# Four conditioned transformer layers over a batch of four sequences

A Trainium2 kernel in raw Bass, and a series of changes to it. Each change is traced through the code, then its result is given.

The kernel runs phases in a fixed order: conditioning vectors, then attention, normalisation and MLP or expert steps for four layers, with most phases looped over the four batches. Each `Step` gives one instruction stream per engine, and each counted instruction or matmul group raises `k.done` of its engine, so a step derives its waits from the counts in `at`. The residual `x`, the scratch tiles `k.hN` and `k.t1` and the eight PSUM banks stay for the whole run, while weights are loaded into `W` and `k.WM` in turn. `start_wait` orders a step behind earlier ones, and semaphores such as `l_w` and `l_m` order readers behind the weight loads. The sync queue stores each batch of `x` when layer 3's DVE count for that batch is reached.

## The inputs

The reference program's inputs, by name, type and shape:

~~~text
x: float32 [4, 512, 512]
cond_2048: float32 [4, 512]
pos_BxS: int32 [4, 512]
mask_1x1xSxS_ff0: float32 [1, 1, 512, 512]
L0_cond_W_ada: float32 [1024, 512]
L0_cond_b_ada: float32 [1024]
L0_cond_Wq: float32 [512, 512]
L0_cond_Wkd: float32 [128, 512]
L0_cond_Wku: float32 [128, 128]
L0_cond_Wvu: float32 [128, 128]
L0_cond_Wo: float32 [512, 512]
L1_cond_ln1_w: float32 [512]
L1_cond_ln1_tw: float32 [512, 512]
L1_cond_ln2_w: float32 [512]
L1_cond_ln2_tw: float32 [512, 512]
L1_cond_Wq: float32 [512, 512]
L1_cond_Wk: float32 [64, 512]
L1_cond_Wv: float32 [64, 512]
L1_cond_Wo: float32 [512, 512]
L1_cond_Wg: float32 [2048, 512]
L1_cond_Wu: float32 [2048, 512]
L1_cond_Wd: float32 [512, 2048]
L2_cond_Wqkv: float32 [1536, 512]
L2_cond_q_bias: float32 [512]
L2_cond_v_bias: float32 [512]
L2_cond_scale_mul_log: float32 [1, 16, 1, 1]
L2_cond_Wproj: float32 [512, 512]
L2_cond_bproj: float32 [512]
L2_cond_Wada: float32 [3072, 512]
L2_cond_bada: float32 [3072]
L2_cond_Wfc1: float32 [2048, 512]
L2_cond_bfc1: float32 [2048]
L2_cond_Wfc2: float32 [512, 2048]
L2_cond_bfc2: float32 [512]
L3_cond_W1: float32 [8, 64, 256]
L3_cond_b1: float32 [8, 256]
L3_cond_W2: float32 [8, 256, 64]
L3_cond_b2: float32 [8, 64]
L3_cond_emb_W: float32 [512, 1024]
L3_cond_emb_b: float32 [1024]
L3_cond_ln_g: float32 [512]
L3_cond_ln_b: float32 [512]
L3_cond_out_W: float32 [512, 512]
L3_cond_out_b: float32 [512]
~~~

## The kernel

This version passes the check below. Parts that the changes do not touch are left out, as marked.

~~~python
from contextlib import ExitStack
import numpy as np
import concourse.bass as bass
from concourse import mybir
F32 = mybir.dt.float32
F32R = mybir.dt.float32r
I32 = mybir.dt.int32
ALU = mybir.AluOpType
ACT = mybir.ActivationFunctionType
AX_X = mybir.AxisListType.X
P = 128
B, T, D = 4, 512, 512
C = D // P
TT = T // P
HID = 2048
HC = 256
NCH = HID // HC
EXP, LAT, FFN = 8, 64, 256
ET = EXP * FFN // P
NAMES = ("pe", "act", "dve", "pool")
class Step:
    n = {}
    def pe(self, k, e, b, at): pass
    def act(self, k, e, b, at): pass
    def dve(self, k, e, b, at): pass
    def pool(self, k, e, b, at): pass
def start_wait(k, e, at, *names, but=()):
    for name in names:
        n = at[name] - (but[1] if but and but[0] == name else 0)
        if n > 0:
            e.wait_ge(k.done[name], n)
class Norm(Step):
    def __init__(s, src, A, Bias, eps, rms=False, func=None, pair=None, extra=None, early=True):
        s.but = ("dve", C - 1) if early else ()
        s.src, s.A, s.Bias, s.eps, s.rms, s.pair, s.extra = src, A, Bias, eps, rms, pair, extra
        s.func = func or ACT.Identity
        s.m = 0 if rms else 1
        s.n = {"pe": 1 + s.m, "dve": s.m * C + 1 + C + (C if pair else 0),
               "act": C + 1 + s.m * C + (C if pair else 0) + (C if extra else 0)}
    def centred(s, k, b, c):
        return s.src(b, c) if s.rms else k.hN[:, c, :]
    def pe(s, k, e, b, at):
        start_wait(k, e, at, "act", "dve", "pool", but=s.but)
        if not s.rms:
            for c in range(C):
                mm = e.matmul(k.bank(0), k.ones[:], s.src(b, c), start=c == 0, stop=c == C - 1)
            mm.then_inc(k.done["pe"], 1)
        start_wait(k, e, at, "dve")
        for c in range(C):
            e.wait_ge(k.done["act"], at["act"] + c + 1)
            mm = e.matmul(k.bank(1), k.ones[:], k.t1[:, c, :], start=c == 0, stop=c == C - 1)
        mm.then_inc(k.done["pe"], 1)
    def dve(s, k, e, b, at):
        start_wait(k, e, at, "act", "dve", "pe", "pool")
        n = s.m * C
        if not s.rms:
            e.wait_ge(k.done["pe"], at["pe"] + 1)
            for c in range(C):
                e.tensor_tensor(k.hN[:, c, :], s.src(b, c), k.bank(0), ALU.subtract)\
                    .then_inc(k.done["dve"], 1)
        e.wait_ge(k.done["act"], at["act"] + C + 1)
        e.reciprocal(k.rstd, k.sd).then_inc(k.done["dve"], 1)
        e.wait_ge(k.done["dve"], at["dve"] + n + 1)
        for c in range(C):
            e.scalar_tensor_tensor(out=k.hN[:, c, :], in0=s.centred(k, b, c), scalar=s.A(b, c),
                                   in1=k.rstd, op0=ALU.mult, op1=ALU.mult)\
                .then_inc(k.done["dve"], 1)
        if s.pair:
            for c in range(C):
                e.wait_ge(k.done["act"], at["act"] + C + 1 + s.m * C + c + 1)
                high = s.pair[0](b, c).bitcast(F32)
                e.tensor_tensor(s.pair[1](b, c), k.hN[:, c, :], high, ALU.subtract)\
                    .then_inc(k.done["dve"], 1)
    def act(s, k, e, b, at):
        start_wait(k, e, at, "act", "dve", "pe", "pool", but=s.but)
        for c in range(C):
            if not s.rms:
                e.wait_ge(k.done["dve"], at["dve"] + c + 1)
            e.activation(k.t1[:, c, :], s.centred(k, b, c), ACT.Square).then_inc(k.done["act"], 1)
        e.wait_ge(k.done["pe"], at["pe"] + s.n["pe"])
        e.activation(k.sd, k.bank(1), ACT.Sqrt, bias=s.eps, scale=1.0)\
            .then_inc(k.done["act"], 1)
        if not s.rms:
            for c in range(C):
                e.wait_ge(k.done["dve"], at["dve"] + C + 1 + c + 1)
                e.activation(k.hN[:, c, :], k.hN[:, c, :], s.func, bias=s.Bias(b, c), scale=1.0)\
                    .then_inc(k.done["act"], 1)
        if s.pair:
            for c in range(C):
                if s.rms:
                    e.wait_ge(k.done["dve"], at["dve"] + 1 + c + 1)
                else:
                    e.wait_ge(k.done["act"], at["act"] + C + 1 + c + 1)
                e.activation(s.pair[0](b, c), k.hN[:, c, :], ACT.Copy).then_inc(k.done["act"], 1)
        if s.extra is not None:
            e.wait_ge(k.done["dve"], at["dve"] + s.m * C + 1 + C)
            for c in range(C):
                e.activation(s.src(b, c), s.src(b, c), ACT.Identity, bias=s.extra(b, c), scale=1.0)\
                    .then_inc(k.done["act"], 1)
class Linear(Step):
    def __init__(s, groups, mats, put_act, put_dve, width=T, only=None, load=None, ready=None):
        s.groups, s.mats, s.put_act, s.put_dve = groups, mats, put_act, put_dve
        s.widths = width if isinstance(width, list) else [width] * groups
        s.only = only if isinstance(only, list) else [only] * groups
        s.load, s.ready = load, ready
        to_act = [s.by(g) == "act" for g in range(groups)]
        s.n = {"pe": groups, "act": sum(to_act), "dve": groups - sum(to_act)}
    def by(s, g):
        return s.only[g] or ("act" if g % 2 == 0 else "dve")
    def count(s, g):
        return sum(s.by(i) == s.by(g) for i in range(g + 1))
    def pe(s, k, e, b, at):
        if s.ready:
            start_wait(k, e, at, "act", "dve", "pool", but=(s.ready[0], s.ready[1] + C - 1))
        else:
            start_wait(k, e, at, "act", "dve", "pool")
        if s.load is not None:
            e.wait_ge(*s.load)
        for g in range(s.groups):
            if g >= 4:
                f = g - 4
                e.wait_ge(k.done[s.by(f)], at[s.by(f)] + s.count(f))
            mats = s.mats(b, g)
            for i, (lhsT, rhs) in enumerate(mats):
                if s.ready and g == 0:
                    e.wait_ge(k.done[s.ready[0]], at[s.ready[0]] - s.ready[1] - (C - 1 - i))
                mm = e.matmul(k.bank(g % 4)[:, 0:s.widths[g]], lhsT, rhs,
                              start=i == 0, stop=i == len(mats) - 1)
            mm.then_inc(k.done["pe"], 1)
    def act(s, k, e, b, at):
        if s.n["act"]:
            start_wait(k, e, at, "act", "dve", "pe", "pool")
        for g in range(s.groups):
            if s.by(g) == "act":
                e.wait_ge(k.done["pe"], at["pe"] + g + 1)
                s.put_act(e, b, g, k.bank(g % 4)[:, 0:s.widths[g]]).then_inc(k.done["act"], 1)
    def dve(s, k, e, b, at):
        if s.n["dve"]:
            start_wait(k, e, at, "act", "dve", "pe", "pool")
        for g in range(s.groups):
            if s.by(g) == "dve":
                e.wait_ge(k.done["pe"], at["pe"] + g + 1)
                s.put_dve(e, b, g, k.bank(g % 4)[:, 0:s.widths[g]]).then_inc(k.done["dve"], 1)
def joined(*parts, only=None, load=None, ready=None):
    where = [(p, g) for p in parts for g in range(p.groups)]
    def pick(name):
# ... lines 147 to 152 left out
    return Linear(len(where), pick("mats"), pick("act"), pick("dve"), [p.widths[g] for p, g in where],
                  only=only, load=load, ready=ready)
class Angles(Step):
    def __init__(s, beside):
        s.beside = beside
# ... lines 158 to 161 left out
    MAGIC = 12582912.0
    TOP = 3.1415925
    def dve(s, k, e, b, at):
        start_wait(k, e, {n: at[n] - s.beside.n.get(n, 0) for n in at}, "act", "dve", "pe", "pool")
        done = [0]
        def inc(ins):
            done[0] += 1
            ins.then_inc(k.done["dve"], 1)
            e.wait_ge(k.done["dve"], at["dve"] + done[0])
        e.wait_ge(k.l_pos, 16)
        ang, kk, r = k.Pb[:, 0, :], k.Pb[:, 1, :], k.scratch[:, 2, :]
        inc(e.tensor_copy(kk, k.pos[:, bass.ds(b, 1), :].rearrange("p o t -> p (o t)")))
        inc(e.tensor_scalar(ang, kk, k.freq[:, 0:1], None, ALU.mult))
        for src, parts, out in ((ang, (s.C1, s.C2, s.C3), k.sint), (r, (s.C1, s.C2), k.cost)):
            inc(e.tensor_scalar(kk, src, 1 / (2 * np.pi), s.MAGIC, ALU.mult, ALU.add))
            inc(e.tensor_scalar(kk, kk, s.MAGIC, None, ALU.subtract))
            for part in parts:
                inc(e.scalar_tensor_tensor(out=r, in0=kk, scalar=-part, in1=src, op0=ALU.mult, op1=ALU.add))
                src = r
            inc(e.tensor_scalar(out, r, s.TOP, -s.TOP, ALU.min, ALU.max))
            if out is k.sint:
                inc(e.tensor_scalar(r, r, float(np.pi / 2), None, ALU.add))
        assert done[0] == s.n["dve"], done
    def act(s, k, e, b, at):
        start_wait(k, e, at, "act", "dve", "pe", "pool")
        e.wait_ge(k.done["dve"], at["dve"] + s.n["dve"])
        e.activation(k.sinr[:], k.sint, ACT.Sin).then_inc(k.done["act"], 1)
        e.activation(k.cosr[:], k.cost, ACT.Sin).then_inc(k.done["act"], 1)
# ... lines 190 to 224 left out
    def pe(s, k, e, b, at):
        start_wait(k, e, at, "act", "dve", "pool")
        for g in range(s.count):
            if g >= 4:
                s.wait(k, e, at, "mult", g - 4)
            e.matmul(k.bank(g % 4), s.perm, s.parts[g][0], start=True, stop=True).then_inc(k.done["pe"], 1)
    def pool(s, k, e, b, at):
        start_wait(k, e, at, "act", "dve", "pe", "pool")
        for g in range(s.count):
            z = s.parts[g][0]
            s.wait(k, e, at, "perm", g)
            e.tensor_tensor(z, z, s.cos, ALU.mult).then_inc(k.done["pool"], 1)
    def act(s, k, e, b, at):
        start_wait(k, e, at, "act", "dve", "pe", "pool")
        for _, name in s.orders["act"]:
            if name in range(s.count):
                s.wait(k, e, at, "add", name)
            s.high(k, e, at, name).then_inc(k.done["act"], 1)
    def dve(s, k, e, b, at):
        start_wait(k, e, at, "act", "dve", "pe", "pool")
        for kind, g in s.orders["dve"]:
            if kind == "mult":
                s.wait(k, e, at, "perm", g)
                if g >= 4:
                    s.wait(k, e, at, "add", g - 4)
                ins = e.tensor_tensor(k.ropet[:, g % 4, :], k.bank(g % 4), s.sin, ALU.mult)
            elif kind == "add":
                s.wait(k, e, at, "mult", g)
                s.wait(k, e, at, "cos", g)
                z = s.parts[g][0]
                ins = e.tensor_tensor(z, z, k.ropet[:, g % 4, :], ALU.add)
            else:
                ins = s.low(k, e, at, g)
            ins.then_inc(k.done["dve"], 1)
class QKNorm(SplitTiles):
# ... lines 260 to 280 left out
    def pe(s, k, e, b, at):
        start_wait(k, e, at, "act", "dve", "pool")
        for kind, index in s.orders["pe"]:
            if kind == "sum":
                for c in range(C):
                    s.wait(k, e, at, "square", (index, c))
                    mm = e.matmul(k.bank(index), k.strip[:, 4 * (C - 1 - c):4 * (C - 1 - c) + P],
                                  (k.scratch, k.hN)[index][:, c, :], start=c == 0, stop=c == C - 1)
            else:
                w, c = index
                s.wait(k, e, at, "inverse", w)
                if w:
                    s.wait(k, e, at, "scale", (0, c))
                mm = e.matmul(k.bank(2 + c), k.sinr[:, c * P:(c + 1) * P], k.Pb[:, w, :], start=True, stop=True)
            mm.then_inc(k.done["pe"], 1)
    def act(s, k, e, b, at):
        start_wait(k, e, at, "act", "dve", "pe", "pool")
        for kind, index in s.orders["act"]:
            if kind == "square":
                w, c = index
                ins = e.activation((k.scratch, k.hN)[w][:, c, :], k.R[:, w, c, :], ACT.Square)
            elif kind == "high":
                if index in s.scaled:
                    s.wait(k, e, at, "scale", index)
                ins = s.high(k, e, at, index)
            else:
                s.wait(k, e, at, "sum", index)
                ins = e.activation(k.Pb[:, index, :], k.bank(index), ACT.Sqrt)
            ins.then_inc(k.done["act"], 1)
    def dve(s, k, e, b, at):
        start_wait(k, e, at, "act", "dve", "pe", "pool")
        for kind, index in s.orders["dve"]:
            if kind == "guard":
                s.wait(k, e, at, "root", index)
                ins = e.tensor_scalar(k.Pb[:, index, :], k.Pb[:, index, :], 1e-12, None, ALU.max)
            elif kind == "inverse":
                s.wait(k, e, at, "guard", index)
                ins = e.reciprocal(k.Pb[:, index, :], k.Pb[:, index, :])
            elif kind == "low":
                ins = s.low(k, e, at, index)
            else:
                w, c = index
                s.wait(k, e, at, "spread", index)
                z = k.R[:, w, c, :]
                ins = e.scalar_tensor_tensor(out=z, in0=z, scalar=1.0 if w else k.smul[:, c:c + 1],
                                             in1=k.bank(2 + c), op0=ALU.mult, op1=ALU.mult)
            ins.then_inc(k.done["dve"], 1)
def three(wh, wl, xh, xl):
    return [(wh, xh), (wh, xl), (wl, xh)]
class Attention(Ordered):
    PARTS = 3
# ... lines 332 to 394 left out
    def pe(s, k, e, b, at):
        start_wait(k, e, at, "act", "dve", "pool")
        for kind, u in s.orders["pe"]:
# ... lines 398 to 417 left out
            else:
                h, part = u
                if part == 0:
                    s.wait(k, e, at, "pad v", (h, 1))
                    s.wait(k, e, at, "copy low", h * TT + TT - 1)
                    if h % s.per == 0 and h >= s.per:
                        s.wait(k, e, at, "outcopy", h // s.per - 1)
                mats = []
                for j in range(TT):
# ... lines 427 to 468 left out
    def act(s, k, e, b, at):
        start_wait(k, e, at, "act", "dve", "pe", "pool")
        for kind, u in s.orders["act"]:
            h, i = divmod(u, TT)
            if kind == "exp":
                s.wait(k, e, at, "max", u)
                dst = k.hN[:, u % C, 0:s.width(u)]
                if not s.biased and u >= C:
                    s.wait(k, e, at, "low", u - C)
                ins = e.activation(dst, dst if s.biased else s.S(k, u)[:, 0:s.width(u)], ACT.Exp, bias=k.nmax[:, u:u + 1],
                                   scale=-1.0 if s.biased else 1.0, accum_out=k.sums[:, u:u + 1])
            elif kind.startswith("copy"):
                p = int(kind == "copy low")
                s.wait(k, e, at, ("turn high", "turn low")[p], u)
                if h >= 2:
                    s.wait(k, e, at, "values", (h - 2, s.PARTS - 1))
                ins = e.activation(k.PT[p][:, h % 2, 0:s.tiles_of(i), i * P:(i + 1) * P],
                                   s.turned(k, u, p).rearrange("p (j q) -> p j q", q=P), ACT.Copy)
            else:
                s.wait(k, e, at, "values", ((u + 1) * s.per - 1, s.PARTS - 1))
                ins = e.activation(k.t1[:, u, :], k.bank(6), ACT.Copy)
            ins.then_inc(k.done["act"], 1)
class Mlp(Ordered):
# ... lines 492 to 550 left out
    def act(s, k, e, b, at):
        start_wait(k, e, at, "act", "dve", "pe", "pool")
        for kind, (st, t) in s.orders["act"]:
            if kind == "act":
                s.wait(k, e, at, "up", (st, t, 0))
                if st >= 2:
                    s.wait(k, e, at, "hidden low", (st - 2, t))
                if s.gated:
                    if st >= 1:
                        s.wait(k, e, at, "gate", (st - 1, t))
                    ins = e.activation(k.t1[:, t, :], k.bank(2 * t), ACT.Silu)
                else:
                    ins = e.activation(k.hN[:, 2 * (st % 2) + t, :], k.bank(t), ACT.Gelu_apprx_tanh,
                                       bias=s.hbias[:, 2 * (st // B) + t:2 * (st // B) + t + 1], scale=1.0)
            else:
                s.wait(k, e, at, "gate" if s.gated else "act", (st, t))
                if st >= 2:
                    s.wait(k, e, at, "down", (st - 2, C - 1))
                ins = e.activation(k.hidH[:, st % 2, t, :], k.hN[:, 2 * (st % 2) + t, :], ACT.Copy)
            ins.then_inc(k.done["act"], 1)
    def dve(s, k, e, b, at):
        start_wait(k, e, at, "act", "dve", "pe", "pool")
        for kind, index in s.orders["dve"]:
            if kind == "high":
                sem, value = s.loaded(index)
                e.wait_ge(sem, value)
                s.split_free(k, e, at, index)
                j, p = divmod(index, len(s.pieces))
# ... lines 579 to 612 left out
def conditioned_stack(nc, a, out):
    ctx = ExitStack()
    with ctx:
        def sb(name, shape, dt=F32):
            return ctx.enter_context(nc.sbuf_tensor("sb_" + name, shape, dt))
        def sem(name):
            return ctx.enter_context(nc.semaphore(name))
        k = Kit()
        psum = ctx.enter_context(nc.psum_tensor("banks", [P, 8, 512], F32))
        k.bank = lambda i: psum[:, i, :]
        x = sb("x", [P, C, B, T])
        k.hN = sb("hN", [P, C, T])
        k.t1 = sb("t1", [P, C, T])
        k.Pb = sb("Pb", [P, 2, T])
# ... lines 627 to 642 left out
        ADA = 48
# ... lines 644 to 649 left out
        def over(scope, name, shape, dt=F32):
            return scope.enter_context(nc.sbuf_tensor("sb_" + name, shape, dt))
        with ExitStack() as inner:
            hide = over(inner, "experts", [P, ET, T])
        with ExitStack() as attention_scope:
            with ExitStack() as inner:
                k.Pr = [over(inner, f"Pr{i}", [P, 2, T], F32R) for i in range(2)]
                k.Qz = [over(inner, f"Qz{i}", [P, 2, T], F32R) for i in range(2)]
# ... lines 658 to 660 left out
            k.K = [over(attention_scope, f"K{i}", [P, C, T], F32R) for i in range(2)]
            with ExitStack() as inner:
                over(inner, "W_used", [P, 8192])
                Vz2 = [over(inner, f"Vz{i}", [P, 2, TT, P], F32R) for i in range(2)]
            W = over(attention_scope, "W", [P, 10240])
            k.bias = over(attention_scope, "bias", [P, TT, T])
            with ExitStack() as inner:
                k.scratch = over(inner, "scratch", [P, 4, T])
            k.PT = [over(attention_scope, f"PT{i}", [P, 2, TT, T], F32R) for i in range(2)]
        with ExitStack() as scope:
            Hs = [over(scope, f"H{i}", [P, C, B, T], F32R) for i in range(2)]
            k.Wsplit = [over(scope, f"Ws{i}", [P, 2, 3072], F32R) for i in range(2)]
            k.hidH = over(scope, "hidH", [P, 2, 2, T], F32R)
            k.hidL = over(scope, "hidL", [P, 2, 2, T], F32R)
            k.WM = over(scope, "WM", [P, 2, 2048])
        Vflat = [v[:].rearrange("p j d -> p (j d)") for v in k.V]
        narrow = [v[:, 0:TT * P].rearrange("p (j d) -> p j d", j=TT) for v in Vflat]
        Vz = [v[:, TT * P:3 * TT * P].rearrange("p (s j d) -> p s j d", s=2, j=TT) for v in Vflat]
        W0, W1 = W[:, 0:8192], W[:, 5248:10240]
        k.HH = lambda b, c: Hs[0][:, c, b, :]
        k.HL = lambda b, c: Hs[1][:, c, b, :]
        k.staged = lambda n, w: k.WM[:, n % 2, 0:w]
        k.cost, k.sint = k.scratch[:, 0, :], k.scratch[:, 1, :]
        vbias = k.cosr[:]
        k.pos = k.bias[:, :, :].bitcast(I32)
        k.ropet = k.scratch[:, :, :]
        k.done = {n: sem(n + "_done") for n in NAMES}
        l_x, l_const, l_cond = sem("l_x"), sem("l_const"), sem("l_cond")
        l_w = [sem(f"l_w{i}") for i in range(4)]
        l_bias = [sem(f"l_bias{i}") for i in range(2)]
        k.l_pos = sem("l_pos")
        l_vb = sem("l_vb")
        l_m = [sem(f"l_m{i}") for i in range(2)]
        s_zero = sem("s_zero")
        s_out = sem("s_out")
        one = lambda b: bass.ds(b, 1)
        k.xs = lambda b, c: x[:, c, one(b), :].rearrange("p o t -> p (o t)")
        modc = lambda tile: (lambda b, c: mod[:, tile + c, one(b)])
        combc = lambda i: (lambda b, c: comb[:, i, c, one(b)])
        hN = lambda b, c: k.hN[:, c, :]
        R = lambda i, c: k.R[:, i, c, :]
        COLS = [("L1_cond_ln1_w", 4), ("L1_cond_ln2_w", 4), ("L2_cond_q_bias", 4), ("L2_cond_bproj", 4),
                ("L2_cond_bfc1", 16), ("L2_cond_bfc2", 4), ("L3_cond_b1", 16), ("L3_cond_b2", 4),
                ("L3_cond_ln_g", 4), ("L3_cond_ln_b", 4), ("L3_cond_out_b", 4)]
        col, o = {}, 0
        for name, n in COLS:
            col[name] = cols[:, o:o + n]
            o += n
        mods = {"L0": 0, "L1a": 8, "L1b": 12, "L2": 16, "L3": 40}
        MODB = [("L0_cond_b_ada", 0, 8), ("L2_cond_bada", 16, 24), ("L3_cond_emb_b", 40, 8)]
# ... lines 711 to 715 left out
        wqkv2, wo2 = view(W0, 0, 3 * D), view(W0, 6144, D)
        w1e, w2e = view(W, 0, P, ET), view(W, 2048, P, ET)
        wout3 = view(W, 4096, D)
        def rows(name):
            return a[name].rearrange("(c p) m -> p c m", p=P)
        def copies(dst, scale=lambda g: 1.0, bias=None):
            def put_act(e, b, g, bank):
                if bias is None:
                    return e.activation(dst(b, g), bank, ACT.Copy, scale=scale(g))
                return e.activation(dst(b, g), bank, ACT.Identity, bias=bias(g), scale=scale(g))
            def put_dve(e, b, g, bank):
                return e.tensor_scalar(dst(b, g), bank, scale(g), None if bias is None else bias(g), ALU.mult,
                                       ALU.bypass if bias is None else ALU.add)
            return put_act, put_dve
        def residual(bias=None, gamma=None):
            def put_dve(e, b, g, bank):
                if gamma is not None:
                    return e.scalar_tensor_tensor(out=k.xs(b, g), in0=bank, scalar=gamma(b, g),
                                                  in1=k.xs(b, g), op0=ALU.mult, op1=ALU.add)
                return e.scalar_tensor_tensor(out=k.xs(b, g), in0=bank, scalar=0.0 if bias is None else bias(g),
                                              in1=k.xs(b, g), op0=ALU.add, op1=ALU.add)
            return None, put_dve
        def dense(w, src):
            return lambda b, g: [(w[:, c, g * P:(g + 1) * P], src(c)) for c in range(C)]
        hsrc = lambda c: k.hN[:, c, :]
        asrc = lambda c: k.t1[:, c, :]
        class Ada(Step):
            n = {"pe": 12}
            def pe(s, k, e, b, at):
                e.wait_ge(l_cond, 16)
                for j in range(12):
                    if j == 4:
                        e.wait_ge(k.done["dve"], 2)
                    e.wait_ge(l_m[j % 2], 16 * (j // 2 + 1))
                    w = k.WM[:, j % 2, 0:C * D].rearrange("p (c m) -> p c m", c=C)
                    for t in range(4):
                        for c in range(C):
                            mm = e.matmul(k.bank(0)[:, 4 * (4 * j + t):4 * (4 * j + t) + 4],
                                          w[:, c, t * P:(t + 1) * P], cond[:, int(j >= 4), c, :],
                                          start=c == 0, stop=c == C - 1)
                    mm.then_inc(k.done["pe"], 1)
            def act(s, k, e, b, at):
                e.wait_ge(l_cond, 16)
                e.activation(cond[:, 1, :, :], cond[:, 0, :, :], ACT.Silu).then_inc(k.done["act"], 1)
                e.wait_ge(l_const, 16 * n_const)
                e.activation(k.smul[:], k.smul[:], ACT.Exp).then_inc(k.done["act"], 1)
            def dve(s, k, e, b, at):
                e.memset(eps5[:], 1e-5).then_inc(k.done["dve"], 1)
                e.wait_ge(k.done["act"], 1)
                e.memset(eps6[:], 1e-6).then_inc(k.done["dve"], 1)
        Ada.n = {"pe": 12, "act": 2, "dve": 2}
        class Mods(Step):
            n = {"dve": 14}
            def dve(s, k, e, b, at):
# ... lines 770 to 781 left out
                for t0, n in ((0, 4), (8, 8), (24, 8), (40, 4)):
                    m = mod[:, t0:t0 + n, :]
                    inc(e.tensor_scalar(m, m, 1.0, None, ALU.add))
                inc(e.tensor_tensor(comb[:, 0], mod[:, 8:12, :], wide(col["L1_cond_ln1_w"]), ALU.mult))
                inc(e.tensor_tensor(comb[:, 1], mod[:, 12:16, :], wide(col["L1_cond_ln2_w"]), ALU.mult))
                inc(e.tensor_tensor(comb[:, 2], mod[:, 20:24, :], wide(col["L2_cond_bfc2"]), ALU.mult))
                inc(e.tensor_tensor(comb[:, 5], mod[:, 16:20, :], wide(col["L2_cond_bproj"]), ALU.mult))
                inc(e.tensor_tensor(comb[:, 3], mod[:, 40:44, :], wide(col["L3_cond_ln_g"]), ALU.mult))
                inc(e.tensor_tensor(comb[:, 4], mod[:, 40:44, :], wide(col["L3_cond_ln_b"]), ALU.mult))
                inc(e.tensor_tensor(comb[:, 4], comb[:, 4], mod[:, 44:48, :], ALU.add))
                assert done[0] == s.n["dve"], done
# ... lines 793 to 796 left out
        def split_v(layer):
            V, width = ((narrow, P), (narrow, 64), (k.V, D))[layer]
            return [(v_at(layer, j), V[0][:, j, 0:width], V[1][:, j, 0:width]) for j in range(TT)]
        put_v = lambda layer: copies(lambda b, g: v_at(layer, g))
        all_tiles = lambda i: TT
        latent = k.t1[:, 0, :]
        inv_root = float(1 / np.sqrt(np.float32(32)))
        layer0 = [
            Norm(k.xs, modc(0), modc(4), eps5[:, 0:1]),
            joined(Linear(1, lambda b, g: [(wkd[:, c, :], hsrc(c)) for c in range(C)],
                          *copies(lambda b, g: latent)),
                   Linear(C, dense(wq0, hsrc), *copies(lambda b, g: R(0, g), lambda g: inv_root)),
                   load=(l_w[0], 80), ready=("act", 0)),
            joined(Linear(TT, lambda b, g: [(latent[:, g * P:(g + 1) * P], wvu)], *put_v(0), width=P),
                   Linear(C, lambda b, g: [(wku[:, g * P:(g + 1) * P], latent)], *copies(lambda b, g: R(1, g)))),
            Rope(split_q + split_k, split_v(0), perm[:, 0, :], k.cosr[:], k.sinr[:]),
            Attention(16, lambda h: h // 4, lambda h: h // 4, l_bias[0], lambda i: i + 1, narrow, Vz),
            Linear(C, dense(wo0, asrc), *residual(), only="dve"),
        ]
        projections1 = joined(
            Linear(TT, lambda b, g: [(k.hN[:, c, g * P:(g + 1) * P], wv1[:, c, :]) for c in range(C)],
                   *put_v(1), width=64),
            Linear(C, dense(wq1, hsrc), *copies(lambda b, g: R(0, g), lambda g: 0.125)),
            Linear(1, lambda b, g: [(wk1[:, c, :], hsrc(c)) for c in range(C)], *copies(lambda b, g: R(1, 0))),
            only="act", load=(l_w[1], 64), ready=("dve", 0))
        layer1a = [
            Norm(k.xs, combc(0), None, eps6[:, 0:1], rms=True),
# ... lines 824 to 828 left out
        ]
        norm1b = [Norm(k.xs, combc(1), None, eps6[:, 0:1], rms=True, pair=(k.HH, k.HL))]
        def put_v2(e, b, g, bank):
            if b == 0 and g == 0:
                e.wait_ge(l_vb, 32)
            return e.tensor_tensor(v_at(2, g), bank, vbias, ALU.add)
        layer2a = [
            Norm(k.xs, modc(24), modc(32), eps6[:, 0:1], extra=combc(5)),
            joined(Linear(TT, lambda b, g: [(k.hN[:, c, g * P:(g + 1) * P], wqkv2[:, c, 2 * D:3 * D])
                                            for c in range(C)], None, put_v2),
                   Linear(C, dense(wqkv2, hsrc), *copies(lambda b, g: R(0, g),
                                                         bias=lambda g: col["L2_cond_q_bias"][:, g:g + 1])),
                   Linear(C, lambda b, g: dense(wqkv2, hsrc)(b, g + C), *copies(lambda b, g: R(1, g))),
                   only=["dve"] * TT + ["act"] * 2 * C, load=(l_w[2], 32), ready=("act", C)),
            QKNorm(split_q + split_k, split_v(2)),
            Attention(16, lambda h: h // 4, lambda h: h, l_bias[1], all_tiles, k.V, Vz2),
            Linear(C, dense(wo2, asrc), *residual(gamma=modc(16)), only="dve"),
        ]
        norm2b = [Norm(k.xs, modc(28), modc(36), eps6[:, 0:1], pair=(k.HH, k.HL), extra=combc(2))]
        gelu_bias = col["L3_cond_b1"]
        def gelu_put(e, b, g, bank):
            return e.activation(hide[:, g, :], bank, ACT.Gelu, bias=gelu_bias[:, g:g + 1], scale=1.0)
        layer3 = [
            Linear(ET, lambda b, g: [(w1e[:, g, :], k.xs(b, g // 4))], gelu_put, None, only="act",
                   load=(l_w[3], 16 * 17)),
            Linear(C, lambda b, g: [(w2e[:, 4 * g + i, :], hide[:, 4 * g + i, :]) for i in range(4)],
                   *copies(hN, bias=lambda g: col["L3_cond_b2"][:, g:g + 1])),
            Norm(hN, combc(3), combc(4), eps5[:, 0:1], func=ACT.Silu, early=False),
            Linear(C, dense(wout3, hsrc), *residual(lambda g: col["L3_cond_out_b"][:, g:g + 1]), only="dve",
                   ready=("act", 0)),
        ]
        l_m_at, seen = {1: [], 2: []}, [16 * 6, 16 * 6]
        for layer, loads in ((1, [2, 1] * NCH), (2, [2] * NCH)):
            for n, m in enumerate(loads):
                seen[n % 2] += 16 * m
                l_m_at[layer].append(seen[n % 2])
        def up(layer_ups):
            return lambda v, slot, c, w, t: k.Wsplit[v][:, slot, (c * layer_ups + w) * HC + t * P:
                                                        (c * layer_ups + w) * HC + (t + 1) * P]
        def down(base):
            return lambda v, slot, t, m: k.Wsplit[v][:, slot, base + t * D + m * P:base + t * D + (m + 1) * P]
        phases = [([Ada(), Mods()], False), (layer0, True), (layer1a, True), (norm1b, True)]
        mlp1 = Mlp(True, [(0, 2 * C * HC), (2 * C * HC, 2 * D)], loaded=lambda n: (l_m[n % 2], l_m_at[1][n]))
        mlp2 = Mlp(False, [(0, 2 * C * HC)], loaded=lambda n: (l_m[n % 2], l_m_at[2][n]),
                   hbias=col["L2_cond_bfc1"], gamma=modc(20))
        mlp1.up, mlp1.down = up(2), down(2 * C * HC)
        mlp2.up, mlp2.down = up(1), down(C * HC)
        phases.append(([mlp1], False))
        phases += [(layer2a, True), (norm2b, True)]
        phases.append(([mlp2], False))
        phases.append((layer3, True))
        starts, total = [], dict.fromkeys(NAMES, 0)
        for stages, looped in phases:
            starts.append(dict(total))
            for n in NAMES:
                total[n] += (B if looped else 1) * sum(st.n.get(n, 0) for st in stages)
        starts.append(dict(total))
        L1P, M1P, L2P, M2P, L3P = 2, 4, 5, 7, 8
        PICK = {"pe": lambda st: st.pe, "act": lambda st: st.act, "dve": lambda st: st.dve,
                "pool": lambda st: st.pool}
        n_const = 11 + len(COLS) + len(MODB) + 1
        def wait_all(e, p):
            for name in NAMES:
                if starts[p][name]:
                    e.wait_ge(k.done[name], starts[p][name])
        def engine(e, name, first, last):
            for (stages, looped), start in list(zip(phases, starts))[first:last]:
                if not any(st.n.get(name, 0) or st.n == {} for st in stages):
                    continue
                per = {n: sum(st.n.get(n, 0) for st in stages) for n in NAMES}
                def body(b):
                    at = {n: start[n] + (b * per[n] if looped else 0) for n in NAMES}
                    for st in stages:
                        PICK[name](st)(k, e, b, at)
                        at = {n: at[n] + st.n.get(n, 0) for n in NAMES}
                if looped:
                    for b in range(B):
# ... lines 906 to 908 left out
        def run_pool(e, first, last):
            engine(e, "pool", first, last)
        block = ctx.enter_context(nc.Block())
        @block.sync
        def _(e):
# ... lines 914 to 917 left out
            for name, count in blocks:
                for j in range(count):
                    if n >= 2:
                        e.wait_ge(k.done["pe"], n - 1)
                    e.dma_start(k.WM[:, n % 2, 0:C * D].rearrange("p (c m) -> p c m", c=C),
                                rows(name)[:, :, j * D:(j + 1) * D]).then_inc(l_m[n % 2], 16)
                    n += 1
                    if n == 1:
                        for c in range(C):
                            e.dma_start(x[:, c, :, :], a["x"][c * P:(c + 1) * P]).then_inc(l_x, 16)
            def wait_phase(p):
                for name in NAMES:
                    if starts[p][name]:
                        e.wait_ge(k.done[name], starts[p][name])
# ... lines 932 to 934 left out
            for j in range(NCH):
# ... lines 936 to 940 left out
                for w, name in enumerate(("L1_cond_Wg", "L1_cond_Wu")):
                    e.dma_start(wup[:, :, w, :], rows(name)[:, :, j * HC:(j + 1) * HC]).then_inc(l_m[0], 16)
                if j:
                    slot_free(mlp1, M1P, 2 * j + 1)
                e.dma_start(k.WM[:, 1, 0:2 * D].rearrange("p (t m) -> p t m", t=2),
                            rows("L1_cond_Wd")[:, 2 * j:2 * j + 2, :]).then_inc(l_m[1], 16)
            for j in range(NCH):
                if j < 2:
                    wait_phase(M2P - 1)
                else:
                    slot_free(mlp2, M2P, j)
                e.dma_start(k.WM[:, j % 2, 0:C * HC].rearrange("p (c m) -> p c m", c=C),
                            rows("L2_cond_Wfc1")[:, :, j * HC:(j + 1) * HC]).then_inc(l_m[j % 2], 16)
                e.dma_start(k.WM[:, j % 2, C * HC:C * HC + 2 * D].rearrange("p (t m) -> p t m", t=2),
                            rows("L2_cond_Wfc2")[:, 2 * j:2 * j + 2, :]).then_inc(l_m[j % 2], 16)
            wait_phase(L3P)
            with e.Fori(0, B) as b:
                per = {n: sum(st.n.get(n, 0) for st in layer3) for n in NAMES}
                e.wait_ge(k.done["dve"], starts[L3P]["dve"] + (b + 1) * per["dve"])
                e.dma_start(out[:, :, one(b), :], x[:, :, one(b), :]).then_inc(s_out, 16)
            e.wait_ge(s_out, 16 * B)
        @block.gpsimd
        def _(e):
            e.dma_start(k.ident[:], a["ident"]).then_inc(l_const, 16)
            e.dma_start(k.ones[:], a["ones"]).then_inc(l_const, 16)
            e.dma_start(k.strip[:], a["strip"]).then_inc(l_const, 16)
            e.dma_start(perm[:], a["perm"].rearrange("w p m -> p w m")).then_inc(l_const, 16)
            e.dma_start(k.cosr[:], a["cos0"]).then_inc(l_const, 16)
            e.dma_start(k.sinr[:], a["sin0"]).then_inc(l_const, 16)
            e.dma_start(k.freq[:], a["freq"]).then_inc(l_const, 16)
            e.dma_start(k.heads[2], a["heads2"]).then_inc(l_const, 16)
            e.dma_start(k.heads[4], a["heads4"]).then_inc(l_const, 16)
            for n in (2, 4):
                e.dma_start(k.places[n], a[f"places{n}"]).then_inc(l_const, 16)
            for name, _ in COLS:
                e.dma_start(col[name], a[name]).then_inc(l_const, 16)
            e.dma_start(k.smul[:], a["L2_cond_scale_mul_log"]).then_inc(l_const, 16)
            e.memset(modb[:], 0.0).then_inc(s_zero, 1)
            e.wait_ge(s_zero, 1)
            for name, t0, n in MODB:
                e.dma_start(modb[:, t0:t0 + n], a[name]).then_inc(l_const, 16)
            e.dma_start(k.bias[:], a["mask0"].rearrange("(i p) t -> p i t", p=P)).then_inc(l_bias[0], 16)
            for dst, name in ((wq0, "L0_cond_Wq"), (wkd, "L0_cond_Wkd"), (wo0, "L0_cond_Wo")):
                e.dma_start(dst, rows(name)).then_inc(l_w[0], 16)
            e.dma_start(wku, a["L0_cond_Wku"]).then_inc(l_w[0], 16)
            e.dma_start(wvu, a["L0_cond_Wvu"]).then_inc(l_w[0], 16)
            for dst, name in ((wq1, "L1_cond_Wq"), (wk1, "L1_cond_Wk"), (wv1, "L1_cond_Wv"), (wo1, "L1_cond_Wo")):
                e.dma_start(dst, rows(name)).then_inc(l_w[1], 16)
            run_pool(e, 0, L1P)
            wait_all(e, L1P)
            e.dma_start(k.pos, a["pos"].rearrange("b t -> (b t)").partition_broadcast(P)
                        .rearrange("p (b t) -> p b t", b=B)).then_inc(k.l_pos, 16)
            run_pool(e, L1P, L2P)
            wait_all(e, L2P)
            e.dma_start(wqkv2, rows("L2_cond_Wqkv")).then_inc(l_w[2], 16)
            e.dma_start(wo2, rows("L2_cond_Wproj")).then_inc(l_w[2], 16)
            e.dma_start(k.bias[:], a["mask"].rearrange("(i p) t -> p i t", p=P)).then_inc(l_bias[1], 16)
            e.dma_start(vbias, a["L2_cond_v_bias"].rearrange("o d -> (o d)").partition_broadcast(P))\
                .then_inc(l_vb, 16)
            e.dma_start(k.sinr[:], a["spread"]).then_inc(l_vb, 16)
            run_pool(e, L2P, L3P)
            wait_all(e, L3P)
            e.memset(W[:, 0:4096], 0.0).then_inc(s_zero, 1)
            e.wait_ge(s_zero, 2)
            for half in range(2):
                src1 = a["L3_cond_W1"].rearrange("(q h) l (t f) -> h l q t f", h=2, t=2)[half]
                dst1 = w1e[64 * half:64 * half + 64].rearrange("l (q h t) f -> l q h t f", h=2, t=2)[:, :, half]
                src2 = a["L3_cond_W2"].rearrange("(q h) (t p) l -> h p q t l", h=2, t=2)[half]
                dst2 = w2e.rearrange("p (q h t) l -> p q h t l", h=2, t=2)[:, :, half, :,
                                                                          64 * half:64 * half + 64]
                for q in range(4):
                    e.dma_start(dst1[:, q], src1[:, q]).then_inc(l_w[3], 16)
                    e.dma_start(dst2[:, q], src2[:, q]).then_inc(l_w[3], 16)
            e.dma_start(wout3, rows("L3_cond_out_W")).then_inc(l_w[3], 16)
            run_pool(e, L3P, len(phases))
        @block.tensor
        def _(e):
            engine(e, "pe", 0, 1)
            e.wait_ge(l_x, 16 * C)
            e.wait_ge(l_const, 16 * n_const)
            engine(e, "pe", 1, len(phases))
        @block.vector
        def _(e):
            engine(e, "dve", 0, 1)
            e.wait_ge(l_x, 16 * C)
            engine(e, "dve", 1, len(phases))
        @block.scalar
        def _(e):
            engine(e, "act", 0, 1)
            e.wait_ge(l_x, 16 * C)
            engine(e, "act", 1, len(phases))
def _layout(inputs):
    g = {n: np.asarray(v) for n, v in inputs.items()}
    T_ = lambda w: np.ascontiguousarray(w.T)
# ... lines 1035 to 1042 left out
    o["L1_cond_Wk"] = T_(np.concatenate([g["L1_cond_Wk"]] * 2))
    for n in ("L3_cond_emb_W", "L3_cond_W1", "L3_cond_W2", "L3_cond_out_W"):
        o[n] = g[n]
    for n in ("L1_cond_ln1_w", "L1_cond_ln2_w", "L2_cond_q_bias", "L2_cond_bproj", "L2_cond_bfc1",
              "L2_cond_bfc2", "L3_cond_b1", "L3_cond_b2", "L3_cond_ln_g", "L3_cond_ln_b", "L3_cond_out_b",
              "L0_cond_b_ada", "L2_cond_bada", "L3_cond_emb_b"):
        o[n] = column(g[n])
# ... lines 1050 to 1076 left out
def kernel(**inputs):
    import concourse.bacc as _bacc
    from concourse.bass_utils import run_bass_kernel_spmd as _run
    nc = _bacc.Bacc("TRN2", target_bir_lowering=False, num_devices=1)
    arrays, aps = {}, {}
    for name, v in {**_layout(inputs), **_constants()}.items():
        arrays["in_" + name] = v
        aps[name] = nc.dram_tensor("in_" + name, v.shape, mybir.dt.from_np(v.dtype), kind="ExternalInput").ap()
    out = nc.dram_tensor("out_x", (P, C, B, T), F32, kind="ExternalOutput").ap()
# ... lines 1086 to 1089 left out
~~~

## The check

Each version is built for the chip and then run in the instruction-level simulator with its race detector on. The run must end, and the outputs must be finite and agree with the reference within bounds. A version can fail by a data race (a PSUM bank conflict among them), a semaphore race, a deadlock, NaN or inf, wrong values, a read of memory that it has not written, or a refusal by the build. The simulator fills memory that was never written with NaN and refuses most reads of bytes that still belong to an earlier tile.

## Change 1, to the kernel above

~~~diff
--- before.py
+++ after.py
@@ -24,34 +24,42 @@
     def act(self, k, e, b, at): pass
     def dve(self, k, e, b, at): pass
     def pool(self, k, e, b, at): pass
-def start_wait(k, e, at, *names, but=()):
+def start_wait(k, e, at, *names, but={}):
     for name in names:
-        n = at[name] - (but[1] if but and but[0] == name else 0)
+        n = at[name] - but.get(name, 0)
         if n > 0:
             e.wait_ge(k.done[name], n)
 class Norm(Step):
     def __init__(s, src, A, Bias, eps, rms=False, func=None, pair=None, extra=None, early=True):
-        s.but = ("dve", C - 1) if early else ()
+        s.early = early
         s.src, s.A, s.Bias, s.eps, s.rms, s.pair, s.extra = src, A, Bias, eps, rms, pair, extra
         s.func = func or ACT.Identity
         s.m = 0 if rms else 1
         s.n = {"pe": 1 + s.m, "dve": s.m * C + 1 + C + (C if pair else 0),
                "act": C + 1 + s.m * C + (C if pair else 0) + (C if extra else 0)}
+    def late(s, b, name):
+        if s.pair and b > 0:
+            ends = C + (C if s.extra else 0)
+            return {"pe": {"act": ends, "dve": C}, "act": {"dve": C}, "dve": {"act": ends - C}}[name]
+        if s.early and name != "dve":
+            return {"dve": C - 1}
+        return {}
     def centred(s, k, b, c):
         return s.src(b, c) if s.rms else k.hN[:, c, :]
     def pe(s, k, e, b, at):
-        start_wait(k, e, at, "act", "dve", "pool", but=s.but)
+        start_wait(k, e, at, "act", "dve", "pool", but=s.late(b, "pe"))
         if not s.rms:
             for c in range(C):
                 mm = e.matmul(k.bank(0), k.ones[:], s.src(b, c), start=c == 0, stop=c == C - 1)
             mm.then_inc(k.done["pe"], 1)
-        start_wait(k, e, at, "dve")
+        if not (s.pair and b > 0):
+            start_wait(k, e, at, "dve")
         for c in range(C):
             e.wait_ge(k.done["act"], at["act"] + c + 1)
             mm = e.matmul(k.bank(1), k.ones[:], k.t1[:, c, :], start=c == 0, stop=c == C - 1)
         mm.then_inc(k.done["pe"], 1)
     def dve(s, k, e, b, at):
-        start_wait(k, e, at, "act", "dve", "pe", "pool")
+        start_wait(k, e, at, "act", "dve", "pe", "pool", but=s.late(b, "dve"))
         n = s.m * C
         if not s.rms:
             e.wait_ge(k.done["pe"], at["pe"] + 1)
@@ -72,7 +80,7 @@
                 e.tensor_tensor(s.pair[1](b, c), k.hN[:, c, :], high, ALU.subtract)\
                     .then_inc(k.done["dve"], 1)
     def act(s, k, e, b, at):
-        start_wait(k, e, at, "act", "dve", "pe", "pool", but=s.but)
+        start_wait(k, e, at, "act", "dve", "pe", "pool", but=s.late(b, "act"))
         for c in range(C):
             if not s.rms:
                 e.wait_ge(k.done["dve"], at["dve"] + c + 1)
@@ -111,7 +119,7 @@
         return sum(s.by(i) == s.by(g) for i in range(g + 1))
     def pe(s, k, e, b, at):
         if s.ready:
-            start_wait(k, e, at, "act", "dve", "pool", but=(s.ready[0], s.ready[1] + C - 1))
+            start_wait(k, e, at, "act", "dve", "pool", but={s.ready[0]: s.ready[1] + C - 1})
         else:
             start_wait(k, e, at, "act", "dve", "pool")
         if s.load is not None:
@@ -687,6 +695,7 @@
         k.done = {n: sem(n + "_done") for n in NAMES}
         l_x, l_const, l_cond = sem("l_x"), sem("l_const"), sem("l_cond")
         l_w = [sem(f"l_w{i}") for i in range(4)]
+        l_down3 = sem("l_down3")
         l_bias = [sem(f"l_bias{i}") for i in range(2)]
         k.l_pos = sem("l_pos")
         l_vb = sem("l_vb")
@@ -850,9 +859,9 @@
             return e.activation(hide[:, g, :], bank, ACT.Gelu, bias=gelu_bias[:, g:g + 1], scale=1.0)
         layer3 = [
             Linear(ET, lambda b, g: [(w1e[:, g, :], k.xs(b, g // 4))], gelu_put, None, only="act",
-                   load=(l_w[3], 16 * 17)),
+                   load=(l_w[3], 16 * 8)),
             Linear(C, lambda b, g: [(w2e[:, 4 * g + i, :], hide[:, 4 * g + i, :]) for i in range(4)],
-                   *copies(hN, bias=lambda g: col["L3_cond_b2"][:, g:g + 1])),
+                   *copies(hN, bias=lambda g: col["L3_cond_b2"][:, g:g + 1]), load=(l_down3, 16 * 9)),
             Norm(hN, combc(3), combc(4), eps5[:, 0:1], func=ACT.Silu, early=False),
             Linear(C, dense(wout3, hsrc), *residual(lambda g: col["L3_cond_out_b"][:, g:g + 1]), only="dve",
                    ready=("act", 0)),
~~~

Paired `Norm` steps take per-engine start allowances from `late` after the first batch, and layer 3's weight waits are divided between `l_w[3]` and a new `l_down3`. Two things are to be checked: whether the issued transfers raise `l_down3` to 16 * 9, and whether the waits left by `late` still order every reuse of `k.hN`, `k.t1` and the banks across batches.

All seventeen layer 3 loads on the gpsimd queue, eight to `dst1`, eight to `dst2` and one to `wout3`, carry `.then_inc(l_w[3], 16)`. The diff creates `l_down3` and only waits on it, so it stays at 0 under a wait for 144.

The paired steps are `norm1b` and `norm2b`. A batch of `norm2b` adds 17 on ACT and 13 on DVE. PE's allowances of 8 and 4 leave open the pair copies, the `s.extra` writes and the pair subtracts; `Sqrt` and the reads of `k.bank(0)` are covered. DVE's allowance of 4 leaves only `s.extra` writes, which touch the previous batch of `x`, not `k.hN`. ACT waits for PE in full before it rewrites `k.t1`. These reuses stay ordered.

PE meets `load=(l_w[3], 16 * 8)` before the wait on `l_down3`. No wait separates the seventeen loads and transfers in flight have no fixed completion order, so different mixes out of 272 can reach 128. That is a semaphore race, and `w1e` may be read unloaded.

Verdict: it fails with a semaphore race.

Result: the version failed with a semaphore race.

~~~text
SemaphoreRace: PE (I-19983) waits for semaphore $110 l_w3 >= 128, which can be met by Pool (I-1604) (incremented it to 16), Pool (I-1605) (incremented it to 32), Pool (I-1606) (incremented it to 48), Pool (I-1607) (incremented it to 64), Pool (I-1608) (incremented it to 80), Pool (I-1609) (incremented it to 96), Pool (I-1610) (incremented it to 112), Pool (I-1611) (incremented it to 128) and also by Pool (I-1613) (incremented it to 160), Pool (I-1614) (incremented it to 176), Pool (I-1615) (incremented it to 192), Pool (I-1616) (incremented it to 208), Pool (I-1617) (incremented it to 224), Pool (I-1618) (incremented it to 240), Pool (I-1619) (incremented it to 256), Pool (I-1620) (incremented it to 272): on hardware the wait may pass after either.
~~~

## Change 2, to the kernel above

~~~diff
--- before.py
+++ after.py
@@ -24,23 +24,30 @@
     def act(self, k, e, b, at): pass
     def dve(self, k, e, b, at): pass
     def pool(self, k, e, b, at): pass
-def start_wait(k, e, at, *names, but=()):
+def start_wait(k, e, at, *names, but={}):
     for name in names:
-        n = at[name] - (but[1] if but and but[0] == name else 0)
+        n = at[name] - but.get(name, 0)
         if n > 0:
             e.wait_ge(k.done[name], n)
 class Norm(Step):
     def __init__(s, src, A, Bias, eps, rms=False, func=None, pair=None, extra=None, early=True):
-        s.but = ("dve", C - 1) if early else ()
+        s.early = early
         s.src, s.A, s.Bias, s.eps, s.rms, s.pair, s.extra = src, A, Bias, eps, rms, pair, extra
         s.func = func or ACT.Identity
         s.m = 0 if rms else 1
         s.n = {"pe": 1 + s.m, "dve": s.m * C + 1 + C + (C if pair else 0),
                "act": C + 1 + s.m * C + (C if pair else 0) + (C if extra else 0)}
+    def late(s, b, name):
+        if s.pair and b > 0:
+            ends = C + (C if s.extra else 0)
+            return {"pe": {"act": ends, "dve": C}, "act": {"dve": C}, "dve": {"act": ends - C}}[name]
+        if s.early and name != "dve":
+            return {"dve": C - 1}
+        return {}
     def centred(s, k, b, c):
         return s.src(b, c) if s.rms else k.hN[:, c, :]
     def pe(s, k, e, b, at):
-        start_wait(k, e, at, "act", "dve", "pool", but=s.but)
+        start_wait(k, e, at, "act", "dve", "pool", but=s.late(b, "pe"))
         if not s.rms:
             for c in range(C):
                 mm = e.matmul(k.bank(0), k.ones[:], s.src(b, c), start=c == 0, stop=c == C - 1)
@@ -72,7 +79,7 @@
                 e.tensor_tensor(s.pair[1](b, c), k.hN[:, c, :], high, ALU.subtract)\
                     .then_inc(k.done["dve"], 1)
     def act(s, k, e, b, at):
-        start_wait(k, e, at, "act", "dve", "pe", "pool", but=s.but)
+        start_wait(k, e, at, "act", "dve", "pe", "pool", but=s.late(b, "act"))
         for c in range(C):
             if not s.rms:
                 e.wait_ge(k.done["dve"], at["dve"] + c + 1)
@@ -111,7 +118,7 @@
         return sum(s.by(i) == s.by(g) for i in range(g + 1))
     def pe(s, k, e, b, at):
         if s.ready:
-            start_wait(k, e, at, "act", "dve", "pool", but=(s.ready[0], s.ready[1] + C - 1))
+            start_wait(k, e, at, "act", "dve", "pool", but={s.ready[0]: s.ready[1] + C - 1})
         else:
             start_wait(k, e, at, "act", "dve", "pool")
         if s.load is not None:
@@ -687,6 +694,7 @@
         k.done = {n: sem(n + "_done") for n in NAMES}
         l_x, l_const, l_cond = sem("l_x"), sem("l_const"), sem("l_cond")
         l_w = [sem(f"l_w{i}") for i in range(4)]
+        l_down3 = sem("l_down3")
         l_bias = [sem(f"l_bias{i}") for i in range(2)]
         k.l_pos = sem("l_pos")
         l_vb = sem("l_vb")
@@ -850,9 +858,9 @@
             return e.activation(hide[:, g, :], bank, ACT.Gelu, bias=gelu_bias[:, g:g + 1], scale=1.0)
         layer3 = [
             Linear(ET, lambda b, g: [(w1e[:, g, :], k.xs(b, g // 4))], gelu_put, None, only="act",
-                   load=(l_w[3], 16 * 17)),
+                   load=(l_w[3], 16 * 8)),
             Linear(C, lambda b, g: [(w2e[:, 4 * g + i, :], hide[:, 4 * g + i, :]) for i in range(4)],
-                   *copies(hN, bias=lambda g: col["L3_cond_b2"][:, g:g + 1])),
+                   *copies(hN, bias=lambda g: col["L3_cond_b2"][:, g:g + 1]), load=(l_down3, 16 * 9)),
             Norm(hN, combc(3), combc(4), eps5[:, 0:1], func=ACT.Silu, early=False),
             Linear(C, dense(wout3, hsrc), *residual(lambda g: col["L3_cond_out_b"][:, g:g + 1]), only="dve",
                    ready=("act", 0)),
@@ -954,10 +962,16 @@
                 e.dma_start(k.WM[:, j % 2, C * HC:C * HC + 2 * D].rearrange("p (t m) -> p t m", t=2),
                             rows("L2_cond_Wfc2")[:, 2 * j:2 * j + 2, :]).then_inc(l_m[j % 2], 16)
             wait_phase(L3P)
-            with e.Fori(0, B) as b:
-                per = {n: sum(st.n.get(n, 0) for st in layer3) for n in NAMES}
-                e.wait_ge(k.done["dve"], starts[L3P]["dve"] + (b + 1) * per["dve"])
-                e.dma_start(out[:, :, one(b), :], x[:, :, one(b), :]).then_inc(s_out, 16)
+            e.wait_ge(s_zero, 2)
+            for half in range(2):
+                src1 = a["L3_cond_W1"].rearrange("(q h) l (t f) -> h l q t f", h=2, t=2)[half]
+                dst1 = w1e[64 * half:64 * half + 64].rearrange("l (q h t) f -> l q h t f", h=2, t=2)[:, :, half]
+                for q in range(4):
+                    e.dma_start(dst1[:, q], src1[:, q]).then_inc(l_w[3], 16)
+            per = sum(st.n.get("dve", 0) for st in layer3)
+            for b in range(B):
+                e.wait_ge(k.done["dve"], starts[L3P]["dve"] + (b + 1) * per)
+                e.dma_start(out[:, :, b, :], x[:, :, b, :]).then_inc(s_out, 16)
             e.wait_ge(s_out, 16 * B)
         @block.gpsimd
         def _(e):
@@ -1000,18 +1014,16 @@
             e.dma_start(k.sinr[:], a["spread"]).then_inc(l_vb, 16)
             run_pool(e, L2P, L3P)
             wait_all(e, L3P)
-            e.memset(W[:, 0:4096], 0.0).then_inc(s_zero, 1)
-            e.wait_ge(s_zero, 2)
+            e.memset(W[:, 0:2048], 0.0).then_inc(s_zero, 1)
+            e.memset(W[:, 2048:4096], 0.0).then_inc(s_zero, 1)
+            e.wait_ge(s_zero, 3)
             for half in range(2):
-                src1 = a["L3_cond_W1"].rearrange("(q h) l (t f) -> h l q t f", h=2, t=2)[half]
-                dst1 = w1e[64 * half:64 * half + 64].rearrange("l (q h t) f -> l q h t f", h=2, t=2)[:, :, half]
                 src2 = a["L3_cond_W2"].rearrange("(q h) (t p) l -> h p q t l", h=2, t=2)[half]
                 dst2 = w2e.rearrange("p (q h t) l -> p q h t l", h=2, t=2)[:, :, half, :,
                                                                           64 * half:64 * half + 64]
                 for q in range(4):
-                    e.dma_start(dst1[:, q], src1[:, q]).then_inc(l_w[3], 16)
-                    e.dma_start(dst2[:, q], src2[:, q]).then_inc(l_w[3], 16)
-            e.dma_start(wout3, rows("L3_cond_out_W")).then_inc(l_w[3], 16)
+                    e.dma_start(dst2[:, q], src2[:, q]).then_inc(l_down3, 16)
+            e.dma_start(wout3, rows("L3_cond_out_W")).then_inc(l_down3, 16)
             run_pool(e, L3P, len(phases))
         @block.tensor
         def _(e):
~~~

Layer 3's `w1e` loads move to the sync queue under `l_w[3]`, the rest count on `l_down3`, and paired `Norm` steps start earlier on two engines through `late`. Two things are to be checked: whether `s_zero` at 2 implies that `W[:, 0:2048]` is cleared before `w1e` is loaded, and whether `late` keeps `k.t1`, `k.sd` and the banks ordered across batches.

The gpsimd queue raises `s_zero` by memsets of `modb`, then `W[:, 0:2048]`, then `W[:, 2048:4096]`, and waits for the first before issuing the others. The Trainium skill's page "GPSIMD Engine Reference" says that a core starts its next instruction after finishing its share, and that an instruction completes when all eight cores are done. The third memset cannot complete ahead of the second, so 2 means that `w1e`'s region is clear. Sync then adds 8 × 16 = 128 to `l_w[3]`, and gpsimd adds 9 × 16 = 144 to `l_down3`, so each PE wait needs every load.

In `norm2b` PE leaves open 8 of 17 ACT increments and 4 of 13 DVE increments. The covered ones include `Sqrt`, which reads `k.bank(1)`, and the subtracts that read `k.bank(0)`. ACT leaves the same 4 DVE increments, all after the reciprocal that reads `k.sd`, and waits in full for PE, which reads `k.t1`. In `norm1b` 4 of 9 stay open on each, again after `Sqrt` and the reciprocal. Every reuse follows its last reader.

Verdict: it passes the check.

Result: the version passed the check.

## Change 3, on top of change 2

~~~diff
--- before.py
+++ after.py
@@ -52,13 +52,14 @@
             for c in range(C):
                 mm = e.matmul(k.bank(0), k.ones[:], s.src(b, c), start=c == 0, stop=c == C - 1)
             mm.then_inc(k.done["pe"], 1)
-        start_wait(k, e, at, "dve")
+        if not (s.pair and b > 0):
+            start_wait(k, e, at, "dve")
         for c in range(C):
             e.wait_ge(k.done["act"], at["act"] + c + 1)
             mm = e.matmul(k.bank(1), k.ones[:], k.t1[:, c, :], start=c == 0, stop=c == C - 1)
         mm.then_inc(k.done["pe"], 1)
     def dve(s, k, e, b, at):
-        start_wait(k, e, at, "act", "dve", "pe", "pool")
+        start_wait(k, e, at, "act", "dve", "pe", "pool", but=s.late(b, "dve"))
         n = s.m * C
         if not s.rms:
             e.wait_ge(k.done["pe"], at["pe"] + 1)
~~~

For paired `Norm` steps after the first batch, `pe` drops its second wait on `dve`, and `dve` starts under the allowance from `late`. Two things are to be checked: whether the shortened `act` wait in `dve` still covers every earlier read of `k.hN`, and whether `pe` needs nothing from the last C `dve` increments before it writes `k.bank(1)`.

The allowance in `dve` is `ends - C` on `act`. In `norm1b`, which has no `extra`, this is 0 and the wait is full. In `norm2b` a batch adds 17 on ACT in the order 4 squares, `Sqrt`, 4 bias steps, 4 pair copies and 4 `s.extra` steps. Allowing 4 leaves only the last group open, and those instructions read and write `s.src(b, c)`, the previous batch of `x`. The squares, bias steps and pair copies are the ACT instructions that read `k.hN`, and they lie within the 13 that are waited for. DVE's wait on its own count stays full.

The last C `dve` increments are the pair subtracts. They read `k.hN` and `s.pair[0]` and write `s.pair[1]`, which lies in `Hs[1]` in SBUF. `k.bank(1)` was last read by `Sqrt`, the 5th ACT increment, and PE's start covers 9 of 17 in `norm2b` and 5 of 9 in `norm1b`. PE reads `k.t1` only after `at["act"] + c + 1`, the square that writes it. Nothing that PE touches depends on those subtracts.

Verdict: it passes the check.

Result: the version passed the check.

## Change 4, to the kernel above

~~~diff
--- before.py
+++ after.py
@@ -954,10 +954,16 @@
                 e.dma_start(k.WM[:, j % 2, C * HC:C * HC + 2 * D].rearrange("p (t m) -> p t m", t=2),
                             rows("L2_cond_Wfc2")[:, 2 * j:2 * j + 2, :]).then_inc(l_m[j % 2], 16)
             wait_phase(L3P)
-            with e.Fori(0, B) as b:
-                per = {n: sum(st.n.get(n, 0) for st in layer3) for n in NAMES}
-                e.wait_ge(k.done["dve"], starts[L3P]["dve"] + (b + 1) * per["dve"])
-                e.dma_start(out[:, :, one(b), :], x[:, :, one(b), :]).then_inc(s_out, 16)
+            e.wait_ge(s_zero, 2)
+            for half in range(2):
+                src1 = a["L3_cond_W1"].rearrange("(q h) l (t f) -> h l q t f", h=2, t=2)[half]
+                dst1 = w1e[64 * half:64 * half + 64].rearrange("l (q h t) f -> l q h t f", h=2, t=2)[:, :, half]
+                for q in range(4):
+                    e.dma_start(dst1[:, q], src1[:, q]).then_inc(l_w[3], 16)
+            per = sum(st.n.get("dve", 0) for st in layer3)
+            for b in range(B):
+                e.wait_ge(k.done["dve"], starts[L3P]["dve"] + (b + 1) * per)
+                e.dma_start(out[:, :, b, :], x[:, :, b, :]).then_inc(s_out, 16)
             e.wait_ge(s_out, 16 * B)
         @block.gpsimd
         def _(e):
~~~

The sync queue gains eight `w1e` loads on `l_w[3]` after `s_zero` reaches 2, and its output loop is unrolled in Python. Two things are to be checked: whether each byte of `w1e` has a single unordered writer across the sync and gpsimd queues, and whether `l_w[3]` at 16 * 17 implies that every weight layer 3 reads has landed.

The gpsimd queue still issues `e.dma_start(dst1[:, q], src1[:, q]).then_inc(l_w[3], 16)` for two halves and four values of `q`. The new sync lines build the same `src1` and `dst1` and issue the same eight copies. Both queues go ahead from `e.wait_ge(s_zero, 2)`, which places each behind the memset of `W[:, 0:4096]` and neither behind the other. Every piece, 64 partitions by 256 elements, has two writers on different DMA queues with no semaphore between them. From the first `q` of the first half this is a data race on `W`.

`l_w[3]` now receives 8 increments from sync and 17 from gpsimd, 25 × 16 = 400, while PE waits for 272. The wait can pass with eight loads still in flight, pieces of `w2e` among them. This second fault comes later, because PE's wait needs completions of loads whose writes already clash. The two copies carry the same words, yet the writes remain unordered; the miscounted wait would also leave the remaining weights unprotected.

Verdict: it fails with a data race.

Result: the version failed with a data race.

~~~text
RaceCondition: Single-core race (core 0)
WRITE(sb_W) without proper synchronization with prior op WRITE(sb_W) that updates l_w3 to 16, but this WRITE only waited on l_w3 >= 0. Both are SDMA packets (numbered per (queue, engine) ring, over the whole run, in the order their producers registered them): prior is packets on HWDGE queue of SP (qSPDynamicHW) engines 0,1,2,3,4,5,6,7,8,9,10,11,12,13,14,15 (#57 on engine 0); current is packets on SWDGE queue 0 (qPoolDynamic) engines 0,1,2,3,4,5,6,7,8,9,10,11,12,13,14,15 (#42 on engine 0): different DMA queues, and nothing but a waited semaphore orders packets across queues. Remedy: wait the ea [cut]
[cut]
~~~

## Change 5, to the kernel above

~~~diff
--- before.py
+++ after.py
@@ -45,7 +45,8 @@
             for c in range(C):
                 mm = e.matmul(k.bank(0), k.ones[:], s.src(b, c), start=c == 0, stop=c == C - 1)
             mm.then_inc(k.done["pe"], 1)
-        start_wait(k, e, at, "dve")
+        if not (s.pair and b > 0):
+            start_wait(k, e, at, "dve")
         for c in range(C):
             e.wait_ge(k.done["act"], at["act"] + c + 1)
             mm = e.matmul(k.bank(1), k.ones[:], k.t1[:, c, :], start=c == 0, stop=c == C - 1)
~~~

For paired `Norm` steps after the first batch, `pe` no longer waits for the full `dve` count before its second group of matmuls. Two things are to be checked: whether the remaining `act` waits order every write of `k.t1` before `pe` reads it, and whether no `dve` instruction still outstanding from the previous batch touches `k.bank(1)` or `k.t1`.

`k.t1[:, c, :]` is written by the ACT squares, and square `c` is increment `at["act"] + c + 1`. PE executes `e.wait_ge(k.done["act"], at["act"] + c + 1)` directly before the matmul that reads that column. ACT in turn waits for the full `pe` count before its first square, so the previous batch's matmuls have finished reading. Both directions of `k.t1` are ordered without the `dve` count.

PE's first wait has `but=s.but`, which is `("dve", C - 1)`, so up to three `dve` increments of the previous batch may be open. The last four of a paired step, out of 9 in `norm1b` and 13 in `norm2b`, are the pair subtracts. They read `k.hN` and `s.pair[0]` and write `s.pair[1]`, which are slices of `Hs`. `k.bank(1)` was last read by `Sqrt` on ACT, and PE's start wait on `act` has no allowance. In `norm2b` the squares also wait for `at["dve"] + c + 1`, which already passes the old count. Neither the bank nor `k.t1` is touched by an open subtract.

Verdict: it passes the check.

Result: the version passed the check.

## Change 6, on top of change 3

~~~diff
--- before.py
+++ after.py
@@ -963,16 +963,10 @@
                 e.dma_start(k.WM[:, j % 2, C * HC:C * HC + 2 * D].rearrange("p (t m) -> p t m", t=2),
                             rows("L2_cond_Wfc2")[:, 2 * j:2 * j + 2, :]).then_inc(l_m[j % 2], 16)
             wait_phase(L3P)
-            e.wait_ge(s_zero, 2)
-            for half in range(2):
-                src1 = a["L3_cond_W1"].rearrange("(q h) l (t f) -> h l q t f", h=2, t=2)[half]
-                dst1 = w1e[64 * half:64 * half + 64].rearrange("l (q h t) f -> l q h t f", h=2, t=2)[:, :, half]
-                for q in range(4):
-                    e.dma_start(dst1[:, q], src1[:, q]).then_inc(l_w[3], 16)
-            per = sum(st.n.get("dve", 0) for st in layer3)
-            for b in range(B):
-                e.wait_ge(k.done["dve"], starts[L3P]["dve"] + (b + 1) * per)
-                e.dma_start(out[:, :, b, :], x[:, :, b, :]).then_inc(s_out, 16)
+            with e.Fori(0, B) as b:
+                per = {n: sum(st.n.get(n, 0) for st in layer3) for n in NAMES}
+                e.wait_ge(k.done["dve"], starts[L3P]["dve"] + (b + 1) * per["dve"])
+                e.dma_start(out[:, :, one(b), :], x[:, :, one(b), :]).then_inc(s_out, 16)
             e.wait_ge(s_out, 16 * B)
         @block.gpsimd
         def _(e):
~~~

The sync queue's eight `w1e` loads and its wait on `s_zero` are removed, and the output stores return to a `Fori` loop. Two things are to be checked: whether another queue still fills `w1e` and raises `l_w[3]` to 16 * 8, and whether the `k.done["dve"]` wait in the loop covers the last write of each batch of `x`.

In the version it starts from, the eight sync loads removed here are exactly the 128 that `load=(l_w[3], 16 * 8)` counts. The gpsimd queue there issues eight `dst2[:, q]` loads and `wout3`, all on `l_down3`; it clears `W[:, 0:2048]` and loads nothing into it afterwards. With the sync loads gone, `w1e` is not filled and `l_w[3]` stays at 0.

Layer 3 adds 2 + 9 + 4 = 15 DVE increments per batch, and the last four are the residual writes of `k.xs(b, g)`. The store's wait for `(b + 1) * per["dve"]` covers the last write of that batch.

PE stops in batch 0 at `e.wait_ge(*s.load)`, 0 against 128. ACT waits for `at["pe"] + 1` before `gelu_put`, so its 16 increments do not come. DVE enters at the second `Linear`, whose `start_wait` asks for those 16. Sync waits for 15 DVE increments before its first store. Gpsimd has no step in layer 3 after its loads. No remaining instruction raises `l_w[3]`, so PE, ACT, DVE and sync stay parked: a deadlock.

Verdict: it deadlocks.

Result: the version deadlocked.

~~~text
DeadlockException: Deadlock detected!
simulate(): machine quiescent with 52 timeline(s) still parked — deadlock:
  core 0 I-19976: parked on DeviceAcquire { device: Engine { engine: PE, component: WAIT_STAGE }, role: OTHER, parts: DeviceParts { mask: 65535, mode: 0 } }
  core 0 I-19976: parked on SemWait { wait: SyncWait { sync_type: semaphore, id: 110, ant_name: Some("l_w3"), wait_mode: sem_ge_imm, wait_value: Some(128), wait_reg: None }, receive_overhead_ns: 29 }
  core 0 I-19977: parked on DeviceAcquire { device: Engine { engine: PE, component: WAIT_STAGE }, role: OTHER, parts: DeviceParts { mask: 65535, mode: 0 } }
  core 0 I-19978: parked on DeviceAcquire { device: Engine { engine: PE, component: WAIT_STAGE }, role: OTHER, parts: DeviceParts { mask: 65535, mode: 0 } }
[cut]
~~~
